# A change to a kernel

A Trainium2 kernel in raw Bass. Each change is traced through the code before it is run; then its result is given, and at the end why.

## The inputs

The reference program's inputs, by name, type and shape:

~~~text
x: float32 [8, 512, 512]
itok_B_0_15: int32 [8]
itok_B_34_63: int32 [8]
fside_Bx16xSxS_0: float32 [8, 16, 512, 512]
itok_B_0_7: int32 [8]
condB_dt: float32 [8]
mask_Bx1xSxS_bk0: bool [8, 1, 512, 512]
L0_cond_down_W: float32 [128, 512]
L0_cond_down_b: float32 [128]
L0_cond_up_W: float32 [512, 128]
L0_cond_up_b: float32 [512]
L0_cond_expert_W: float32 [16, 128, 128]
L0_cond_expert_b: float32 [16, 128]
L0_cond_domain_emb: float32 [16, 128]
L0_cond_ln_gamma: float32 [512]
L0_cond_ln_beta: float32 [512]
L1_cond_W_ada: float32 [512, 1024]
L1_cond_b_ada: float32 [1024]
L1_cond_Wq: float32 [512, 512]
L1_cond_bq: float32 [512]
L1_cond_Wk: float32 [512, 512]
L1_cond_bk: float32 [512]
L1_cond_Wv: float32 [512, 512]
L1_cond_bv: float32 [512]
L1_cond_Wo: float32 [512, 512]
L1_cond_bo: float32 [512]
L1_cond_W1: float32 [512, 2048]
L1_cond_b1: float32 [2048]
L1_cond_W2: float32 [2048, 512]
L1_cond_b2: float32 [512]
L1_cond_g2: float32 [512]
L1_cond_beta2: float32 [512]
L2_cond_Wi: float32 [8, 512, 2048]
L2_cond_bi: float32 [8, 2048]
L2_cond_Wo: float32 [8, 2048, 512]
L2_cond_bo: float32 [8, 512]
L2_cond_gamma: float32 [8, 512]
L2_cond_beta: float32 [8, 512]
L3_cond_A_grid: float32 [2, 512, 512]
L3_cond_B_grid: float32 [3, 512, 512]
~~~

## The kernel

This version passes the check below. Parts that the changes do not touch are left out, as marked.

~~~python
import math
from contextlib import ExitStack
import numpy as np
import concourse.bass as bass
from concourse import mybir
ALU = mybir.AluOpType
ACT = mybir.ActivationFunctionType
F32 = mybir.dt.float32
F16 = mybir.dt.float16
# ... lines 10 to 16 stand in the diff
T = S // P
C = D // P
NE0, A = 16, 128
H, HD = 16, 32
G = H // 4
FF = 2048
NF = FF // P
NE2 = 8
WS = 256.0
# ... lines 26 to 29 left out
class Banks:
    def __init__(self, order, unsignalled=()):
        self.uses = [0] * 8
        self.place = {}
        last = {bank: key for key, bank in order}
        self.first, seen = {}, set()
        for key, bank in order:
            self.first[key] = bank not in seen
            seen.add(bank)
            self.place[key] = (bank, self.uses[bank], last[bank])
            self.uses[bank] += key[0] not in unsignalled
            last[bank] = key
def rsqrt_steps(dve, link, v, y, a, seed_bits, v_bits, fused=True):
    link(dve.tensor_scalar(seed_bits, v_bits, -0.5, RSQRT_SEED, ALU.mult, ALU.add))
    for _ in range(3):
        link(dve.tensor_tensor(a, y, y, ALU.mult))
        if not fused:
            link(dve.tensor_tensor(a, a, v, ALU.mult))
            link(dve.tensor_scalar(a, a, -0.5, 1.5, ALU.mult, ALU.add))
            link(dve.tensor_tensor(y, a, y, ALU.mult))
            continue
# ... lines 51 to 103 stand in the diff
            return ctx.enter_context(nc.sbuf_tensor(name, shape, dt))
        def sem(name):
            return ctx.enter_context(nc.semaphore(name))
        wq, wk, wv, wo = ([sb(f"w{n}_{h}", [P, C, D], F16) for h in ("hi", "lo")] for n in "qkvo")
        wdown = [sb(f"wdown_{h}", [P, C, A], F16) for h in ("hi", "lo")]
        wup = [sb(f"wup_{h}", [P, D], F16) for h in ("hi", "lo")]
        wexp = [sb(f"wexp_{h}", [P, A], F16) for h in ("hi", "lo")]
        ident = sb("ident", [P, P], F32)
        ident_bf = sb("ident_bf", [P, P], BF16)
        down_b = sb("down_b", [P, 1], F32)
        bq, bk, bv = (sb(f"b{n}", [P, C], F32) for n in "qkv")
# ... lines 115 to 121 left out
        exp_raw = sb("exp_raw", [P, A], F32)
        exp_eff = sb("exp_eff", [P, A], F32)
        exp_vec = sb("exp_vec", [P, 2], F32)
        exp_bias = sb("exp_bias", [P, 1], F32)
# ... lines 126 to 155 stand in the diff
        freq = sb("freq", [P, 2], F32)
        ang = sb("ang", [P, C, B], F32)
        turns = sb("turns", [P, C, B], F32)
        emb = sb("emb", [P, C, B], F32)
        w_ada = bias[:, :, :, :].rearrange("p n t s -> p n (t s)")
        b_ada = x1[0:B, 0:2, :].rearrange("p t d -> p (t d)")
        rows = x1[0:B, 2:4, :].rearrange("p t d -> p (t d)")
# ... lines 163 to 168 left out
        psum = [ctx.enter_context(nc.psum_tensor(f"bank{i}", [P, S], F32)) for i in range(8)]
        full = [sem(f"bank{i}_full") for i in range(8)]
        raw_in = [sem(f"raw{i}_in") for i in range(2)]
# ... lines 172 to 180 left out
        bias_in = [sem(f"bias{i}_in") for i in range(NB)]
# ... lines 182 to 194 left out
        rows_ready = sem("ada_rows_ready")
        rows_out = sem("ada_rows_out")
        pool_chain = sem("pool_chain")
# ... lines 198 to 209 stand in the diff
        rstd_ready = sem("rstd_ready")
        gained = sem("gained")
        scaled0 = sem("scaled0")
        ln0_ready = sem("ln0_ready")
        scaled1 = sem("scaled1")
# ... lines 215 to 221 stand in the diff
        ctx_ready = sem("ctx_ready")
        ctx_hi = sem("ctx_hi")
        ctx_split = sem("ctx_split")
        x2_ready = sem("x2_ready")
        x2_out = sem("x2_out")
# ... lines 227 to 234 stand in the diff
            for s in BEGUN[name]:
                eng.sem_inc(s, 1)
# ... lines 237 to 244 stand in the diff
            bank, _, last = banks.place[key]
            signal, per, k = read_by(last)
            if last[0] == "S":
                k += last[1] * T
            if last[0] == "T":
                k += last[1] * T // 2
            pe.wait_ge(signal, base.get(signal, 0) + it * per + (0 if banks.first[key] else k + 1))
            return psum[bank]
        def arrived(eng, it, key):
            bank, before, _ = banks.place[key]
            eng.wait_ge(full[bank], it * banks.uses[bank] + before + 1)
            return psum[bank]
        def full_of(key):
            return full[banks.place[key][0]]
        FIRST = [("xT", c) for c in range(C)] + [("down",), ("expert",)] + [("up", t) for t in range(T)]
        FIRST += [("x1T", c) for c in range(C)]
        FIRST_BANK = {key: i if i < 6 else i - 6 for i, key in enumerate(FIRST)}
        def before_it(it):
            return 0 if it is None else it + 1
        def l0_tile(eng, it, key):
            if it is None:
                eng.wait_ge(first_full, FIRST.index(key) + 1)
                return psum[FIRST_BANK[key]]
            return arrived(eng, it, key)
        WEIGHTS = [("down_WT", wdown), ("up_WT", wup), ("Wq", wq), ("Wk", wk), ("Wv", wv), ("Wo", wo)]
# ... lines 270 to 276 stand in the diff
            n = tile.shape[-1] * (tile.shape[1] if len(tile.shape) == 3 else 1)
            v = raw[:, i % 2, :, :].rearrange("p t s -> p (t s)")[:, 0:n]
            return v.rearrange("p (c n) -> p c n", c=tile.shape[1]) if len(tile.shape) == 3 else v
        @block.sync
        def _(sp):
# ... lines 282 to 294 left out
            def load_weight(i):
# ... lines 296 to 298 left out
                src = a[name]
                if len(hi.shape) == 3 and name != "down_WT":
                    src = src.rearrange("(c p) n -> p c n", p=P)
                sp.dma_start(raw_view(i, hi), src).then_inc(raw_in[i % 2], 16)
# ... lines 303 to 306 left out
            load_expert(slice(0, 1))
            for dst, src in VECS:
                sp.dma_start(dst, src).then_inc(vec_in, 16)
# ... lines 310 to 315 left out
            sp.dma_start(ada_rows, rows).then_inc(rows_out, 16)
            sp.wait_ge(rows_out, 16)
            load_ada(0)
            load_weight(4)
            load_weight(5)
            with sp.Fori(0, B) as it:
# ... lines 322 to 329 stand in the diff
                sp.wait_ge(x1b_ready, it * T + T)
                sp.wait_ge(x1_hi, it * C + C)
                load_x(nxt)
                sp.wait_ge(x1_ready, it * T + T)
                load_expert(bass.ds(nxt, 1))
# ... lines 335 to 347 stand in the diff
        def _(pool):
            pool.memset(ident[:, :], 0.0).then_inc(ident_set, 1)
            pool.wait_ge(ident_set, 1)
            pool.affine_select(out=ident[:, :], in_=ident[:, :], compare_op=ALU.not_equal, fill=1.0, base=0,
                               pattern=[[-1, P]], channel_multiplier=1).then_inc(ident_set, 1)
            pool.wait_ge(ident_set, 2)
            pool.tensor_copy(ident_bf[:, :], ident[:, :]).then_inc(ident_set, 1)
# ... lines 355 to 360 left out
            def rstd_of_norm(base, q, which):
                def link(ins):
                    pool_link(base, ins)
                    pool.sem_inc(pool_carrier, 1)
                pool.wait_ge(stats_ready, q * (2 * T) + (which + 1) * T)
                pool.sem_inc(pool_carrier, 1)
# ... lines 367 to 376 left out
                l0_tile(pool, it, ("xT", C - 1))
# ... lines 378 to 400 left out
            with pool.Fori(0, B) as it:
                pool.wait_ge(x2_out, 1 + it * 64)
# ... lines 403 to 407 left out
        def _(pe):
            begin(pe, "tensor")
            pe.wait_ge(ident_set, 3)
            def three(out, w, x, first, last):
                pe.matmul(out, w[0], x[0], start=first, stop=False)
                pe.matmul(out, w[0], x[1], start=False, stop=False)
                return pe.matmul(out, w[1], x[0], start=False, stop=last)
            def transposes(bank, c):
                for t in range(T):
                    mm = pe.transpose(bank[:, t * P:(t + 1) * P], xin[:, t, c * P:(c + 1) * P], ident[:, :])
                return mm
            def l0_products(it, key):
                q = before_it(it)
                name, i = key[0], key[-1]
                bank = psum[FIRST_BANK[key]] if it is None else claim(pe, it, key)
                if name == "xT":
                    pe.wait_ge(x_in, q * 16 + 16)
                    mm = transposes(bank, i)
                if name == "x1T":
                    pe.wait_ge(x1_ready, q * T + T)
                    mm = transposes(bank, i)
                if name == "down":
                    pe.wait_ge(xT_split, q * C + C)
                    for c in range(C):
                        mm = three(bank[:, :], [w[:, c, :] for w in wdown], [x[:, c, :] for x in xT], c == 0, c == C - 1)
                if name == "expert":
                    pe.wait_ge(expert_ready, q + 1)
                    pe.wait_ge(g_split, q + 1)
                    mm = three(bank[:, :], [w[:, :] for w in wexp], hT, True, True)
                if name == "up":
                    pe.wait_ge(e_split, q + 1)
                    mm = three(bank[:, :], [x[:, i * P:(i + 1) * P] for x in hT], [w[:, :] for w in wup], True, True)
                mm.then_inc(first_full if it is None else full_of(key), 1)
# ... lines 441 to 446 left out
            for i in range(2):
                for c in range(C):
                    mm = pe.matmul(psum[6 + i][0:B, :], emb[:, c, :], w_ada[:, c, i * D:(i + 1) * D],
                                   start=(c == 0), stop=(c == C - 1))
                mm.then_inc(ada_full, 1)
# ... lines 452 to 454 left out
            with pe.Fori(0, B) as it:
                pe.wait_ge(x1T_split, it * C + C)
                for name, w in (("q", wq), ("k", wk)):
                    for m in range(C):
                        bank = claim(pe, it, (name, m))
                        for c in range(C):
                            mm = three(bank[:, :], [p[:, c, m * P:(m + 1) * P] for p in w],
                                       [x[:, c, :] for x in x1T], c == 0, c == C - 1)
                        mm.then_inc(full_of((name, m)), 1)
                for t in range(T):
                    if t == 2:
                        for c in range(C):
                            l0_products(it, ("xT", c))
                    bank = claim(pe, it, ("v", t))
                    for c in range(C):
                        mm = three(bank[:, :], [x[:, c, t * P:(t + 1) * P] for x in x1T],
                                   [p[:, c, :] for p in wv], c == 0, c == C - 1)
# ... lines 472 to 528 stand in the diff
            def l0_part(it, key):
                q = before_it(it)
                if key[0] == "xT":
                    bank = l0_tile(act, it, key)
                    act.activation(xT[0][:, key[1], :], bank[:, :], ACT.Copy).then_inc(x_hi, 1)
                if key[0] == "x1T":
                    bank = l0_tile(act, it, key)
                    act.activation(x1T[0][:, key[1], :], bank[:, :], ACT.Copy).then_inc(x1_hi, 1)
                if key[0] == "down":
                    bank = l0_tile(act, it, key)
                    act.activation(hid32[:, :], bank[:, :], ACT.Gelu, scale=1.0 / WS, bias=down_b[:, :])\
                        .then_inc(hid_ready, 1)
                if key[0] == "expert":
                    act.wait_ge(expert_ready, q + 1)
                    act.wait_ge(g_split, q + 1)
                    bank = l0_tile(act, it, key)
                    act.activation(hid32[:, :], bank[:, :], ACT.Identity, scale=1.0 / WS, bias=exp_bias[:, :])\
                        .then_inc(hid_ready, 1)
                if key[0] in ("scale0", "scale1"):
                    which, t = int(key[0] == "scale1"), key[1]
                    act.wait_ge(rstd_ready, q * 2 + which + 1)
                    act.activation(xin[:, t, :], xin[:, t, :], ACT.Identity, scale=rstd[:, t:t + 1],
                                   bias=shift[:, t:t + 1]).then_inc(scaled1 if which else scaled0, 1)
            def weight_hi(i):
                hi = WEIGHTS[i][1][0]
                act.wait_ge(raw_in[i % 2], 16 * (i // 2 + 1))
                act.activation(weight_view(hi), raw_view(i, hi), ACT.Copy, scale=WS).then_inc(weights_hi, 1)
# ... lines 556 to 562 left out
            for key in FIRST[:C + 2]:
                l0_part(None, key)
            weight_hi(2)
            weight_hi(3)
            for t in range(T):
                l0_part(None, ("scale0", t))
            for t in range(T):
                l0_part(None, ("scale1", t))
            weight_hi(4)
            weight_hi(5)
            act.wait_ge(weights_split, len(WEIGHTS))
# ... lines 574 to 589 stand in the diff
                            l0_part(it, ("xT", c))
# ... lines 591 to 621 stand in the diff
                    act.wait_ge(x2_ready, 1 + it * T + t + 1)
                    act.dma_start(x2_dram[it, t * P:(t + 1) * P, :], x1[:, t, :]).then_inc(x2_out, 16)
            act.wait_ge(x2_out, 1 + B * 64)
        @block.vector
        def _(dve):
            links = [0]
            def chained(base):
                def link(ins):
                    links[0] += 1
                    ins.then_inc(chain, 1)
                    dve.wait_ge(chain, base + links[0])
# ... lines 633 to 640 left out
            lo, k = ang[:, 0:2, :], turns[:, 0:2, :]
# ... lines 642 to 645 left out
            hi, over = ang[:, 2:4, :], turns[:, 2:4, :]
# ... lines 647 to 658 left out
            def weight_lo(i):
                hi, lo = WEIGHTS[i][1]
                dve.wait_ge(weights_hi, i + 1)
                dve.scalar_tensor_tensor(out=weight_view(lo), in0=raw_view(i, hi), scalar=WS, in1=weight_view(hi),
                                         op0=ALU.mult, op1=ALU.subtract).then_inc(weights_split, 1)
            def l0_part(link, it, part):
# ... lines 665 to 677 left out
                if name == "xT":
                    bank = psum[FIRST_BANK[part] if it is None else banks.place[part][0]]
                    dve.wait_ge(x_hi, q * C + i + 1)
                    dve.tensor_tensor(xT[1][:, i, :], bank[:, :], xT[0][:, i, :], ALU.subtract).then_inc(xT_split, 1)
                if name in ("g", "e"):
                    dve.wait_ge(hid_ready, q * 2 + (1 if name == "g" else 2))
                    link(dve.tensor_copy(hT[0], hid32[:, :]))
                    dve.tensor_tensor(hT[1], hid32[:, :], hT[0], ALU.subtract)\
                        .then_inc(g_split if name == "g" else e_split, 1)
                if name == "y":
                    bank = l0_tile(dve, it, ("up", i))
                    dve.wait_ge(xb_ready, q * T + i + 1)
                    dve.scalar_tensor_tensor(out=xin[:, i, :], in0=bank[:, :], scalar=1.0 / WS, in1=xin[:, i, :],
                                             op0=ALU.mult, op1=ALU.add).then_inc(y_ready, 1)
                if name in ("stats0", "stats1"):
                    dve.wait_ge(y_ready if name == "stats0" else ln0_ready, q * T + i + 1)
                    link(dve.bn_stats(stats[:, i, :], xin[:, i, :]))
                    dve.sem_inc(carrier, 1)
                    dve.bn_aggr(mv[:, i, :], stats[:, i, :]).then_inc(stats_ready, 1)
                if name == "x1T":
                    bank = psum[FIRST_BANK[part] if it is None else banks.place[part][0]]
                    dve.wait_ge(x1_hi, q * C + i + 1)
                    dve.tensor_tensor(x1T[1][:, i, :], bank[:, :], x1T[0][:, i, :], ALU.subtract).then_inc(x1T_split, 1)
# ... lines 701 to 709 left out
            for part in DVE_L0.values():
                l0_part(link, None, part)
                if part == ("stats0", T - 1):
# ... lines 713 to 717 left out
                    dve.tensor_scalar(rows[:, 0:D], rows[:, 0:D], 1.0, None, ALU.add).then_inc(rows_ready, 1)
                if part in (("stats0", T - 1), ("stats1", T - 1)):
                    which = int(part[0] == "stats1")
                    weight_lo(todo.pop(0))
                    if which:
                        dve.wait_ge(ada_in, 16)
                    for t in range(T):
                        dve.wait_ge((scaled0, scaled1)[which], t + 1)
                        dve.tensor_tensor(xin[:, t, :], xin[:, t, :], (ln_g[:, :], ada[:, 0, :])[which], ALU.mult)\
# ... lines 727 to 729 left out
            for c in range(C):
                l0_part(link, None, ("x1T", c))
            before = links[0]
# ... lines 733 to 792 stand in the diff
                    bank = arrived(dve, it, ("wo", t))
                    dve.wait_ge(x1b_ready, it * T + t + 1)
                    dve.scalar_tensor_tensor(out=x1[:, t, :], in0=bank[:, :], scalar=1.0 / WS, in1=x1[:, t, :],
                                             op0=ALU.mult, op1=ALU.add).then_inc(x2_ready, 1)
            assert links[0] == LINKS_A, [0, links[0]]
STEPS = 2 * NF
# ... lines 799 to 807 left out
def ffn_pass(nc, a, x2_dram, out):
    order, ring = [], 0
# ... lines 810 to 823 left out
    banks = Banks(order)
    with ExitStack() as ctx:
        def sb(name, shape, dt):
            return ctx.enter_context(nc.sbuf_tensor(name, shape, dt))
        def sem(name):
            return ctx.enter_context(nc.semaphore(name))
        w1 = [sb(f"w1_{h}", [P, C, FF], F16) for h in ("hi", "lo")]
        w2 = [sb(f"w2_{h}", [P, NF, D], F16) for h in ("hi", "lo")]
        wl = [sb(f"wl_{h}", [P, NW, 2 * D], F16) for h in ("hi", "lo")]
        raw = sb("raw2", [P, 2, 2 * D], F32)
        ident = sb("ident2", [P, P], F32)
# ... lines 835 to 845 left out
        xT = [sb(f"x3T_{h}", [P, C, S], F16) for h in ("hi", "lo")]
        g32 = sb("g32", [P, 2, S], F32)
        gT = [sb(f"g2T_{h}", [P, 4, S], F16) for h in ("hi", "lo")]
# ... lines 849 to 853 left out
        vsp = [sb(f"vsp_{h}", [P, T, D], F16) for h in ("hi", "lo")]
        msp = [sb(f"msp_{h}", [P, T, D], F16) for h in ("hi", "lo")]
# ... lines 856 to 862 left out
        psum = [ctx.enter_context(nc.psum_tensor(f"ffn_bank{i}", [P, S], F32)) for i in range(8)]
        full = [sem(f"ffn_bank{i}_full") for i in range(8)]
# ... lines 865 to 908 left out
        carrier = sem("ffn_wait_carrier")
        block = ctx.enter_context(nc.Block())
        BEGUN = {"vector": (sum_ready, chunk_split, y_done, r_ready, g_split),
                 "gpsimd": (beta_prod,), "scalar": (gelu_ready, out_ready, *out_stored)}
        base = {s: 1 for sems in BEGUN.values() for s in sems}
        base[h2T_split] = C
        def begin(eng, name):
            for s in BEGUN[name]:
                eng.sem_inc(s, 1)
        def claim(pe, it, key):
            bank, _, last = banks.place[key]
            k = last[1]
            signal, per = {"h2T": (h2T_split, C), "x3T": (x3T_split, C), "up": (gelu_ready, STEPS),
                           "L3": (sum_ready, T)}[last[0]]
            pe.wait_ge(signal, base.get(signal, 0) + it * per + (0 if banks.first[key] else k + 1))
            return psum[bank]
        def arrived(eng, it, key):
            bank, before, _ = banks.place[key]
            eng.wait_ge(full[bank], it * banks.uses[bank] + before + 1)
            return psum[bank]
        def full_of(key):
            return full[banks.place[key][0]]
# ... lines 931 to 936 left out
        for c in range(C):
            for half in range(2):
                cols = slice(half * 1024, (half + 1) * 1024)
                PIECES.append((a["W1"][c * P:(c + 1) * P, cols], w1[0][:, c, cols], w1[1][:, c, cols]))
        for k in range(0, NF, 2):
            src = a["W2"][k * P:(k + 2) * P, :].rearrange("(k p) n -> p k n", p=P)
            PIECES.append((src, w2[0][:, k:k + 2, :], w2[1][:, k:k + 2, :]))
        RAWS = [raw[:, 0, :], raw[:, 1, :]]
        RAWS += [v.rearrange("p k d -> p (k d)") for v in (prod[:, 0:2, :], prod[:, 2:4, :], tmp[:, :, :], outt[:, :, :])]
        NR = len(RAWS)
# ... lines 947 to 951 left out
        def stencil_load(sp, it, kind, t):
            rows = slice(t * P, (t + 1) * P)
            if kind == "alpha":
# ... lines 955 to 958 left out
                for i, g in enumerate((0, 2, 4)):
                    sp.dma_start(grid[:, i, :], a["grids"][g, rows, :]).then_inc(alpha_in, 16)
            else:
                into = grid
# ... lines 963 to 966 left out
                if after_loop(it):
                    into = x2n
                for i, g in enumerate((1, 3)):
                    sp.dma_start(into[:, i, :], a["grids"][g, rows, :]).then_inc(beta_in, 16)
        @block.sync
        def _(sp):
            sp.dma_start(idx[:, :], a["idx2"].rearrange("(o b) -> o b", o=1)).then_inc(idx_in, 16)
            sp.dma_start(x2n[:, :, :], x2_dram[0].rearrange("(t p) d -> p t d", p=P)).then_inc(x2_in, 16)
            for dst, src in COLS:
                sp.dma_start(dst, src).then_inc(vec_in, 16)
            sp.dma_start(dmat[:, :, :], a["dmat"]).then_inc(dmat_in, 16)
            sp.dma_start(halo_w[:, :], a["halo"]).then_inc(dmat_in, 16)
            for i, (src, _, _) in enumerate(PIECES):
                if i >= NR:
                    sp.wait_ge(w_split, i - NR + 1)
                sp.dma_start(piece_raw(i), src).then_inc(w_raw_in[i % NR], 16)
            sp.wait_ge(w_split, len(PIECES))
            sp.wait_ge(idx_clipped, 1)
            with sp.Fori(0, B) as it:
                e = sp.value_load(idx[0:1, bass.ds(it, 1)], min_val=0, max_val=NE2 - 1)
                def load_chunk(k):
                    sp.wait_ge(chunk_split, 1 + it * NF + max(0, k - 1))
                    sp.dma_start(raw[:, k % 2, :], a["W_l2"][e, k]).then_inc(chunk_in[k % 2], 16)
# ... lines 990 to 1027 left out
        def beta_products(pool, it, t):
            pool.wait_ge(beta_in, (it * T + t + 1) * 32)
            into, grids = (h2, x2n) if after_loop(it) else (prod, grid)
# ... lines 1031 to 1094 left out
            def three(out, w, x, first, last):
                pe.matmul(out, w[0], x[0], start=first, stop=False)
                pe.matmul(out, w[0], x[1], start=False, stop=False)
                return pe.matmul(out, w[1], x[0], start=False, stop=last)
# ... lines 1099 to 1233 left out
                def link(ins):
                    mark(ins)
                    dve.wait_ge(chain, base + links[0])
# ... lines 1237 to 1398 left out
def four_layers(nc, a, out):
    ada_rows = nc.dram_tensor("ada_rows", (B, 2 * D), F32).ap()
    x2 = nc.dram_tensor("x2_rows", (B, S, D), F32).ap()
# ... lines 1402 to 1423 left out
    half = D // 2
# ... lines 1425 to 1457 left out
~~~

## The check

Each version is built for the chip and then run in the instruction-level simulator with its race detector on. The run must end, and the outputs must be finite and agree with the reference within bounds. A version can fail by a data race, a semaphore race, a deadlock, NaN or inf, wrong values, a read of memory that it has not written, or a refusal by the build. The simulator fills memory that was never written with NaN and refuses most reads of bytes that still belong to an earlier tile.

## Change 1, to the kernel above

~~~diff
--- before.py
+++ after.py
@@ -10,7 +10,7 @@
 BF16 = mybir.dt.bfloat16
 I32 = mybir.dt.int32
 U8 = mybir.dt.uint8
-LINKS_A = 26
+LINKS_A = 18
 LINKS_B = 134
 P = 128
 B, S, D = 8, 512, 512
@@ -51,53 +51,41 @@
         link(dve.scalar_tensor_tensor(out=a, in0=a, scalar=-0.5, in1=v, op0=ALU.mult, op1=ALU.mult))
         link(dve.scalar_tensor_tensor(out=y, in0=a, scalar=1.5, in1=y, op0=ALU.add, op1=ALU.mult))
 HT = H * T
-LAG_T = 5
-LAG_PV = 3
-RING_H = 5
-SLOTS_ALL = HT + 11
-def pv_slot(g, kb):
-    return T * (4 * g + 3) + kb + LAG_T + LAG_PV
-def rinv_slot(g):
-    return 4 * T * (g + 1) + 2
-def groups_before(h):
-    return (h - RING_H) // 4 + 1 if h >= RING_H else 0
-def turn_slot(g):
-    return 4 * T * (g + 1) + 4
-def ctx_slot(g):
-    return pv_slot(g, T - 1) + 1
+NQ = G * T
+SLOTS_ALL = NQ + 4
+NR = 3
+def pv_parts(u):
+    return [(v, kb) for v in range(NQ // 2) for kb in range(T) if 2 * v + 3 + kb // 2 == u]
 PE_L0 = {4: ("expert",)} | {8 + 2 * t: ("up", t) for t in range(T)}
 ACT_L0 = {5: ("expert",)} | {31 + 2 * t: ("scale0", t) for t in range(T)} \
     | {56 + 2 * t: ("scale1", t) for t in range(T)}
 DVE_L0 = {2: ("g",), 6: ("e",)} | {9 + 2 * t: ("y", t) for t in range(T)} \
     | {19 + 2 * t: ("stats0", t) for t in range(T)} | {45 + 2 * t: ("stats1", t) for t in range(T)}
+def extras(table, u):
+    return [table[n] for n in range(T * u, T * u + T) if n in table]
 def attention_slots():
     order, ring = [], 0
-    for n in range(SLOTS_ALL):
-        if n < HT:
-            order.append((("S", n // T, n % T), n % 3))
-        if n in PE_L0:
-            order.append((PE_L0[n], 3 + ring % 3))
+    for u in range(SLOTS_ALL):
+        if u < NQ:
+            order += [(("S", u, i), i) for i in range(4)]
+        for v, kb in pv_parts(u):
+            if v % 2 == 0 and kb == 0:
+                order.append((("ctx", v // 2), 7))
+        keys = [("T", u - 1, i) for i in range(4)] if 0 < u <= NQ else []
+        keys += [("R", g) for g in range(G) if u == 4 * g + 5]
+        for key in keys + extras(PE_L0, u):
+            order.append((key, 4 + ring % 3))
             ring += 1
-        if 0 <= n - LAG_T < HT:
-            m = n - LAG_T
-            order.append((("T", m // T, m % T), 3 + ring % 3))
-            ring += 1
-        for g in range(G):
-            if n == pv_slot(g, 0):
-                order.append((("ctx", g), 6 + g % 2))
-            if n == turn_slot(g):
-                order.append((("R", g), 3 + ring % 3))
-                ring += 1
     return order
 def attention_pass(nc, a, ada_rows, x2_dram):
-    order = [(("q", c), c) for c in range(C)]
-    order += [(("k", c), 4 + c) for c in range(C)]
-    order += [(("v", t), t) for t in range(2)]
-    order += [(("xT", c), 4 + c) for c in range(C)]
-    order += [(("v", t), t) for t in range(2, T)] + [(("down",), 4)]
+    order = [(("q", c), 4 + c) for c in range(C)]
+    order += [(("k", c), c) for c in range(C)]
+    order += [(("v", t), 4 + t) for t in range(2)]
+    order += [(("xT", c), c) for c in range(C)]
+    order += [(("v", t), 4 + t) for t in range(2, T)] + [(("down",), 4)]
     order += attention_slots()
-    order += [(("x1T", c), 3 + c) for c in range(C)]
-    order += [(("wo", t), (0, 1, 2, 7)[t]) for t in range(T)]
+    order += [(("x1T", c), 4 + c) for c in range(C)]
+    order += [(("wo", t), t) for t in range(T)]
     banks = Banks(order, ("ctx",))
     with ExitStack() as ctx:
         def sb(name, shape, dt):
@@ -126,30 +114,25 @@
         xin = sb("xin", [P, T, D], F32)
         x1 = sb("x1", [P, T, D], F32)
         xT = [sb(f"xT_{h}", [P, C, S], F16) for h in ("hi", "lo")]
-        q_st = sb("q_st", [P, H, S], F16)
-        k_st = sb("k_st", [P, H, S], F16)
+        q32 = sb("q32", [P, C, S], F32)
+        k32 = sb("k32", [P, C, S], F32)
         v32 = sb("v32", [P, T, D], F32)
         mask_raw = sb("mask_raw", [P, T, S], U8)
         mask_add = sb("mask_add", [P, T, S], BF16)
         NB = 4
         bias = sb("bias", [P, NB, 2, S], F32)
-        NT = 4
-        negs = sb("negs", [P, NT, S], F32)
-        nmax = sb("nmax", [P, 2, T], F32)
+        tiles = sb("tiles", [P, 4 * NR, S], F32)
+        nmax = sb("nmax", [P, 2, 4], F32)
         rsum = sb("rsum", [P, T, H], F32)
         rinv = sb("rinv", [P, T, 4], F32)
         rinv_x = sb("rinv_x", [P, T, P], F32)
         rinv_T = sb("rinv_T", [P, S], F32)
         ctx32 = sb("ctx32", [P, S], F32)
-        prob = sb("prob", [P, 2, T, S], F32)
-        pT = sb("pT", [P, RING_H, T, S], F32)
-        qT, kT = ([pT[:, w, 2 * h:2 * h + 2, :].rearrange("p t s -> p (t s)").bitcast(F16)
-                   .rearrange("p (c s) -> p c s", c=C) for h in range(2)] for w in range(2))
+        pT = sb("pT", [P, 2, 4, T, 2 * P], F32)
         hid32 = rinv_T
         hT = [ctx32[:, h * D // 2:(h + 1) * D // 2].bitcast(F16) for h in range(2)]
-        f32t = negs
-        raw = prob
-        x1T = [prob[:, 0, 2 * h:2 * h + 2, :].rearrange("p t s -> p (t s)").bitcast(F16)
+        raw = tiles[:, 0:8, :].rearrange("p (w t) s -> p w t s", w=2)
+        x1T = [tiles[:, 4 + 2 * h:6 + 2 * h, :].rearrange("p t s -> p (t s)").bitcast(F16)
                .rearrange("p (c s) -> p c s", c=C) for h in range(2)]
         steps_i = sb("steps_i", [P, B], I32)
         steps = sb("steps", [P, B], F32)
@@ -198,12 +181,11 @@
         pool_carrier = sem("pool_wait_carrier")
         xT_split = sem("xT_split")
         x1T_split = sem("x1T_split")
-        f32_ready = sem("f32_ready")
+        q32_ready = sem("q32_ready")
+        k32_ready = sem("k32_ready")
         g_split = sem("g_split")
         e_split = sem("e_split")
-        qk_split = sem("qk_split")
         v32_ready = sem("v32_ready")
-        qk_stacked = sem("qk_stacked")
         xb_ready = sem("xb_ready")
         y_ready = sem("y_ready")
         scored = sem("scored")
@@ -215,7 +197,7 @@
         x1_ready = sem("x1_ready")
         x1b_ready = sem("x1b_ready")
         prob_ready = sem("prob_ready")
-        pT_ready = [sem("pT_even_ready"), sem("pT_odd_ready")]
+        pT_ready = [sem("pT_even_ready_by_act"), sem("pT_odd_ready_by_dve")]
         pv_done = sem("pv_done")
         rinv_ready = sem("rinv_ready")
         rinv_T_ready = sem("rinv_T_ready")
@@ -227,8 +209,8 @@
         chain = sem("dve_chain")
         carrier = sem("wait_carrier")
         block = ctx.enter_context(nc.Block())
-        BEGUN = {"vector": (x2_ready, pT_ready[0], ctx_ready, scored, ctx_split),
-                 "scalar": (x2_out, prob_ready, pT_ready[1], v32_ready), "tensor": (pv_done,)}
+        BEGUN = {"vector": (x2_ready, pT_ready[1], ctx_ready, scored, ctx_split),
+                 "scalar": (x2_out, prob_ready, pT_ready[0], v32_ready), "tensor": (pv_done,)}
         base = {s: 1 for sems in BEGUN.values() for s in sems}
         base |= {xT_split: C, hid_ready: 2, y_ready: T, x1T_split: C}
         def begin(eng, name):
@@ -237,8 +219,8 @@
         def read_by(key):
             name, k = key[0], key[-1] if len(key) > 1 else 0
             return {"xT": (xT_split, C, k), "down": (hid_ready, 2, 0), "expert": (hid_ready, 2, 1),
-                    "up": (y_ready, T, k), "x1T": (x1T_split, C, k), "q": (f32_ready, 8, k),
-                    "k": (f32_ready, 8, 4 + k), "v": (v32_ready, T, k), "S": (scored, H * T, k),
+                    "up": (y_ready, T, k), "x1T": (x1T_split, C, k), "q": (q32_ready, C, k),
+                    "k": (k32_ready, C, k), "v": (v32_ready, T, k), "S": (scored, H * T, k),
                     "T": (pT_ready[k % 2], H * T // 2, k // 2), "R": (rinv_T_ready, G, k),
                     "ctx": (ctx_ready, G, k), "wo": (x2_ready, T, k)}[name]
         def claim(pe, it, key):
@@ -270,7 +252,6 @@
         VECS = [(down_b[:, :], a["down_b"]), (bq[:, :], a["bq"]), (bk[:, :], a["bk"]), (bv[:, :], a["bv"]),
                 (up_b[:, :], a["up_b"].partition_broadcast(P)), (ln_g[:, :], a["ln_g"].partition_broadcast(P)),
                 (ln_b[:, :], a["ln_b"].partition_broadcast(P)), (bo[:, :], a["bo"].partition_broadcast(P))]
-        SLOTS = [(0, 0, 0), (1, 1, 0), (2, 0, 1)]
         def weight_view(tile):
             return tile[:, :, :] if len(tile.shape) == 3 else tile[:, :]
         def raw_view(i, tile):
@@ -322,8 +303,8 @@
                 nxt = (it + 1) % B
                 def load_bias(n):
                     sp.wait_ge(scored, 1 + it * (T * H) + max(0, 2 * (n - NB) + 2))
-                    h, j = n // 2, n % 2
-                    src = a["bias"][it, h, j * 2 * P:(j + 1) * 2 * P, :].rearrange("(t p) s -> p t s", p=P)
+                    u, h = n // 2, 4 * (n // 8) + 2 * (n % 2)
+                    src = a["bias"][it, h:h + 2, (u % T) * P:(u % T + 1) * P, :].rearrange("h p s -> p h s")
                     sp.dma_start(bias[:, n % NB, :, :], src).then_inc(bias_in[n % NB], 16)
                 for n in range(NB):
                     load_bias(n)
@@ -335,13 +316,6 @@
                 load_ada(nxt)
                 sp.wait_ge(mask_ready, it * 1 + 1)
                 load_mask(nxt)
-                for which, (parts, stack) in enumerate(((qT, q_st), (kT, k_st))):
-                    sp.wait_ge(qk_split, it * 2 * C + (which + 1) * C)
-                    for i in range(4):
-                        for slot in SLOTS:
-                            sp.dma_start(
-                                stack[32 * slot[0]:32 * slot[0] + 32, :, :].rearrange("p (c i) s -> p i c s", i=4)[:, i],
-                                parts[slot[1 + which]][32 * i:32 * i + 32, :, :]).then_inc(qk_stacked, 16)
                 for n in range(NB, 2 * H):
                     load_bias(n)
         @block.gpsimd
@@ -472,57 +446,72 @@
                     mm.then_inc(full_of(("v", t)), 1)
                 l0_products(it, ("down",))
                 pe.wait_ge(mask_ready, it * 1 + 1)
-                pe.wait_ge(qk_stacked, it * 384 + 384)
-                for n in range(SLOTS_ALL):
-                    if n < HT:
-                        h, j = n // T, n % T
-                        bank = claim(pe, it, ("S", h, j))
+                pe.wait_ge(q32_ready, it * C + C)
+                pe.wait_ge(k32_ready, it * C + C)
+                def scores(u):
+                    g, j = u // T, u % T
+                    for i in range(4):
+                        bank = claim(pe, it, ("S", u, i))
                         pe.matmul(bank[:, :], ident_bf[:, :], mask_add[:, j, :], start=True, stop=False)
-                        pe.matmul(bank[:, :], q_st[0:96, h, j * P:(j + 1) * P], k_st[0:96, h, :],
-                                  start=False, stop=True).then_inc(full_of(("S", h, j)), 1)
-                    if n in PE_L0:
-                        l0_products(it, PE_L0[n])
-                    if 0 <= n - LAG_T < HT:
-                        h, j = (n - LAG_T) // T, (n - LAG_T) % T
-                        if j == 0:
-                            pe.wait_ge(prob_ready, 1 + it * HT + T * (h + 1))
-                        bank = claim(pe, it, ("T", h, j))
-                        for t in range(T):
-                            mm = pe.transpose(bank[:, t * P:(t + 1) * P], prob[:, h % 2, t, j * P:(j + 1) * P],
-                                              ident[:, :])
-                        mm.then_inc(full_of(("T", h, j)), 1)
+                    for i in range(4):
+                        rows = slice(HD * i, HD * i + HD)
+                        pe.matmul(psum[i][:, :], q32[rows, g, j * P:(j + 1) * P], k32[rows, g, :],
+                                  start=False, stop=True).then_inc(full[i], 1)
+                def values(v, kb):
+                    g = v // 2
+                    if kb == 0:
+                        if v % 2 == 0:
+                            claim(pe, it, ("ctx", g))
+                        pe.wait_ge(v32_ready, 1 + it * T + T)
+                        for half in range(2):
+                            pe.wait_ge(pT_ready[half], 1 + it * (HT // 2) + 4 * v + 4)
+                    cols = slice((v % 2) * 2 * P, (v % 2) * 2 * P + 2 * P)
+                    for i in range(4):
+                        h = 4 * g + i
+                        mm = pe.matmul(psum[7][HD * i:HD * i + HD, cols], v32[:, kb, h * HD:(h + 1) * HD],
+                                       pT[:, v % 2, i, kb, :], start=kb == 0, stop=kb == T - 1)
+                    if kb == T - 1:
+                        mm.then_inc(pv_done, 1)
+                def turn(u, i):
+                    pe.wait_ge(prob_ready, 1 + it * HT + 4 * u + i + 1)
+                    bank = claim(pe, it, ("T", u, i))
+                    for t in range(T):
+                        mm = pe.transpose(bank[:, t * P:(t + 1) * P], tiles[:, 4 * (u % NR) + i, t * P:(t + 1) * P],
+                                          ident[:, :])
+                    mm.then_inc(full_of(("T", u, i)), 1)
+                def out_products(c):
+                    pe.wait_ge(ctx_split, 1 + it * G + c + 1)
+                    for t in range(T):
+                        if c == 0:
+                            claim(pe, it, ("wo", t))
+                        mm = three(psum[t][:, :], [x[:, c, t * P:(t + 1) * P] for x in xT],
+                                   [p[:, c, :] for p in wo], c == 0, c == C - 1)
+                        if c == C - 1:
+                            mm.then_inc(full_of(("wo", t)), 1)
+                for u in range(SLOTS_ALL):
+                    if u < NQ:
+                        scores(u)
+                    if u == NQ + 1:
+                        out_products(0)
+                        out_products(1)
+                    for v, kb in pv_parts(u):
+                        values(v, kb)
+                    if 0 < u <= NQ:
+                        for i in range(4):
+                            turn(u - 1, i)
                     for g in range(G):
-                        for kb in range(T):
-                            if n != pv_slot(g, kb):
-                                continue
-                            key = ("ctx", g)
-                            if kb == 0:
-                                claim(pe, it, key)
-                                pe.wait_ge(v32_ready, 1 + it * T + T)
-                            bank = psum[banks.place[key][0]]
-                            pe.wait_ge(pT_ready[kb % 2], 1 + it * (HT // 2) + 2 * (4 * g + 3) + kb // 2 + 1)
-                            for i in range(4):
-                                h = 4 * g + i
-                                mm = pe.matmul(bank[HD * i:HD * i + HD, :], v32[:, kb, h * HD:(h + 1) * HD],
-                                               pT[:, h % RING_H, kb, :], start=kb == 0, stop=kb == T - 1)
-                            if kb == T - 1:
-                                mm.then_inc(pv_done, 1)
-                        if n == turn_slot(g):
+                        if u == 4 * g + 5:
                             bank = claim(pe, it, ("R", g))
                             pe.wait_ge(rinv_ready, it * G + g + 1)
                             for t in range(T):
                                 mm = pe.transpose(bank[:, t * P:(t + 1) * P], rinv_x[:, t, :], ident[:, :])
                             mm.then_inc(full_of(("R", g)), 1)
+                    for key in extras(PE_L0, u):
+                        l0_products(it, key)
+                out_products(2)
                 for c in range(C):
                     l0_products(it, ("x1T", c))
-                into = [claim(pe, it, ("wo", t)) for t in range(T)]
-                for c in range(C):
-                    pe.wait_ge(ctx_split, 1 + it * G + c + 1)
-                    for t in range(T):
-                        mm = three(into[t][:, :], [x[:, c, t * P:(t + 1) * P] for x in xT],
-                                   [p[:, c, :] for p in wo], c == 0, c == C - 1)
-                        if c == C - 1:
-                            mm.then_inc(full_of(("wo", t)), 1)
+                out_products(3)
         @block.scalar
         def _(act):
             begin(act, "scalar")
@@ -574,16 +563,10 @@
             for c in range(C):
                 l0_part(None, ("x1T", c))
             with act.Fori(0, B) as it:
-                def to_f32(n, key, scale, bias_ap):
-                    bank = arrived(act, it, key)
-                    if n >= 2:
-                        act.wait_ge(qk_split, it * 2 * C + n - 1)
-                    act.activation(f32t[:, n % 2, :], bank[:, :], ACT.Identity, scale=scale, bias=bias_ap)\
-                        .then_inc(f32_ready, 1)
                 for m in range(C):
-                    to_f32(m, ("q", m), 1.0 / (WS * math.sqrt(HD)), bq[:, m:m + 1])
-                for m in range(C):
-                    to_f32(C + m, ("k", m), 1.0 / WS, bk[:, m:m + 1])
+                    bank = arrived(act, it, ("q", m))
+                    act.activation(q32[:, m, :], bank[:, :], ACT.Identity, scale=1.0 / (WS * math.sqrt(HD)),
+                                   bias=bq[:, m:m + 1]).then_inc(q32_ready, 1)
                 for t in range(T):
                     if t == 2:
                         for c in range(C):
@@ -591,31 +574,34 @@
                     bank = arrived(act, it, ("v", t))
                     act.activation(v32[:, t, :], bank[:, :], ACT.Copy, scale=1.0 / WS).then_inc(v32_ready, 1)
                 l0_part(it, ("down",))
-                for n in range(SLOTS_ALL):
-                    if 0 <= n - LAG_T < HT:
-                        h, j = (n - LAG_T) // T, (n - LAG_T) % T
-                        if j % 2:
-                            bank = arrived(act, it, ("T", h, j))
-                            act.wait_ge(pv_done, 1 + it * G + groups_before(h))
-                            act.activation(pT[:, h % RING_H, j, :], bank[:, :], ACT.Copy).then_inc(pT_ready[1], 1)
-                    if n < HT:
-                        h, j = n // T, n % T
-                        act.wait_ge(scored, 1 + it * HT + n + 1)
-                        act.activation(prob[:, h % 2, j, :], negs[:, j % NT, :], ACT.Exp, scale=-1.0,
-                                       bias=nmax[:, h % 2, j:j + 1],
-                                       accum_out=rsum[:, j, h:h + 1]).then_inc(prob_ready, 1)
-                    if n in ACT_L0:
-                        l0_part(it, ACT_L0[n])
-                    for g in range(G):
-                        if n == turn_slot(g) + 1:
-                            bank = arrived(act, it, ("R", g))
-                            act.wait_ge(ctx_ready, 1 + it * G + g)
-                            act.wait_ge(e_split, it + 2)
-                            act.activation(rinv_T[:, :], bank[:, :], ACT.Copy).then_inc(rinv_T_ready, 1)
-                        if n == ctx_slot(g):
-                            act.wait_ge(ctx_ready, 1 + it * G + g + 1)
-                            act.activation(xT[0][:, g, :], ctx32[:, :], ACT.Identity, bias=bv[:, g:g + 1])\
-                                .then_inc(ctx_hi, 1)
+                def evacuate(u, i):
+                    bank = arrived(act, it, ("T", u, i))
+                    act.wait_ge(pv_done, 1 + it * (NQ // 2) + max(0, u // 2 - 1))
+                    act.activation(pT[:, (u // 2) % 2, i, :, (u % 2) * P:(u % 2 + 1) * P],
+                                   bank[:, :].rearrange("p (t q) -> p t q", t=T), ACT.Copy).then_inc(pT_ready[0], 1)
+                for u in range(SLOTS_ALL):
+                    for i in range(4):
+                        n = 4 * u + i
+                        if u < NQ:
+                            tile = tiles[:, 4 * (u % NR) + i, :]
+                            h, j = 4 * (u // T) + i, u % T
+                            act.wait_ge(scored, 1 + it * HT + n + 1)
+                            act.activation(tile, tile, ACT.Exp, scale=-1.0, bias=nmax[:, u % 2, i:i + 1],
+                                           accum_out=rsum[:, j, h:h + 1]).then_inc(prob_ready, 1)
+                        if i % 2 == 0 and 0 < u <= NQ:
+                            evacuate(u - 1, i)
+                        if n in ACT_L0:
+                            l0_part(it, ACT_L0[n])
+                        for g in range(G):
+                            if u == 4 * g + 7 and i == 0:
+                                act.wait_ge(ctx_ready, 1 + it * G + g + 1)
+                                act.activation(xT[0][:, g, :], ctx32[:, :], ACT.Identity, bias=bv[:, g:g + 1])\
+                                    .then_inc(ctx_hi, 1)
+                            if u == 4 * g + 5 and i == 3:
+                                bank = arrived(act, it, ("R", g))
+                                act.wait_ge(ctx_ready, 1 + it * G + g)
+                                act.wait_ge(e_split, it + 2)
+                                act.activation(rinv_T[:, :], bank[:, :], ACT.Copy).then_inc(rinv_T_ready, 1)
                 for c in range(C):
                     l0_part(it, ("x1T", c))
                 for t in range(T):
@@ -733,60 +719,55 @@
             with dve.Fori(0, B) as it:
                 links[0] = 0
                 link = chained(it * LINKS_A + before)
-                def split_f32(k, hi, lo, signal):
-                    dve.wait_ge(f32_ready, it * 8 + k + 1)
-                    src = f32t[:, k % 2, :]
-                    link(dve.tensor_copy(hi, src))
-                    dve.tensor_tensor(lo, src, hi, ALU.subtract).then_inc(signal, 1)
                 dve.wait_ge(mask_in, it * 16 + 16)
                 dve.tensor_scalar(mask_add[:, :, :], mask_raw[:, :, :], NEG, None, ALU.mult).then_inc(mask_ready, 1)
-                for m in range(C):
-                    split_f32(m, qT[0][:, m, :], qT[1][:, m, :], qk_split)
                 l0_part(link, it, ("expert_weights",))
                 for m in range(C):
-                    split_f32(C + m, kT[0][:, m, :], kT[1][:, m, :], qk_split)
+                    bank = arrived(dve, it, ("k", m))
+                    dve.tensor_scalar(k32[:, m, :], bank[:, :], 1.0 / WS, bk[:, m:m + 1], ALU.mult, ALU.add)\
+                        .then_inc(k32_ready, 1)
                 for c in range(C):
                     l0_part(link, it, ("xT", c))
-                for n in range(SLOTS_ALL):
+                for u in range(SLOTS_ALL):
+                    for i in range(4):
+                        n = 4 * u + i
+                        if u < NQ:
+                            half = n // 2
+                            bank = arrived(dve, it, ("S", u, i))
+                            if i % 2 == 0:
+                                dve.wait_ge(bias_in[half % NB], (it * (2 * H // NB) + half // NB + 1) * 16)
+                            dve.sem_inc(carrier, 1)
+                            dve.tensor_tensor_reduce(tiles[:, 4 * (u % NR) + i, :], bank[:, :], bias[:, half % NB, i % 2, :],
+                                                     -1.0, 3.0e38, ALU.add, ALU.min, nmax[:, u % 2, i:i + 1])\
+                                .then_inc(scored, 1)
+                        if n in DVE_L0:
+                            l0_part(link, it, DVE_L0[n])
+                    if 0 < u <= NQ:
+                        for i in (1, 3):
+                            bank = arrived(dve, it, ("T", u - 1, i))
+                            v = (u - 1) // 2
+                            dve.wait_ge(pv_done, 1 + it * (NQ // 2) + max(0, v - 1))
+                            dve.tensor_copy(pT[:, v % 2, i, :, ((u - 1) % 2) * P:((u - 1) % 2 + 1) * P],
+                                            bank[:, :].rearrange("p (t q) -> p t q", t=T)).then_inc(pT_ready[1], 1)
                     for g in range(G):
-                        if n == rinv_slot(g):
-                            dve.wait_ge(prob_ready, 1 + it * HT + 4 * T * (g + 1))
+                        if u == 4 * g + 4:
+                            dve.wait_ge(prob_ready, 1 + it * HT + 16 * (g + 1))
                             link(dve.reciprocal(rinv[:, :, :], rsum[:, :, 4 * g:4 * g + 4]))
                             dve.tensor_copy(rinv_x[:, :, :].rearrange("p t (i d) -> p t i d", d=HD),
                                             rinv[:, :, :].unsqueeze(3).to_broadcast([P, T, 4, HD]))\
                                 .then_inc(rinv_ready, 1)
-                        if n == ctx_slot(g):
-                            bank = psum[banks.place["ctx", g][0]]
-                            dve.wait_ge(pv_done, 1 + it * G + g + 1)
+                        if u == 4 * g + 6:
+                            dve.wait_ge(pv_done, 1 + it * (NQ // 2) + 2 * g + 2)
                             dve.wait_ge(rinv_T_ready, it * G + g + 1)
                             dve.wait_ge(ctx_split, 1 + it * G + g)
-                            dve.tensor_tensor(ctx32[:, :], bank[:, :], rinv_T[:, :], ALU.mult)\
+                            dve.tensor_tensor(ctx32[:, :], psum[7][:, :], rinv_T[:, :], ALU.mult)\
                                 .then_inc(ctx_ready, 1)
-                        if n == ctx_slot(g) + 1:
+                        if u == 4 * g + 7:
                             dve.wait_ge(ctx_hi, it * G + g + 1)
                             dve.wait_ge(ctx_ready, 1 + it * G + g + 1)
                             dve.scalar_tensor_tensor(out=xT[1][:, g, :], in0=ctx32[:, :], scalar=bv[:, g:g + 1],
                                                      in1=xT[0][:, g, :], op0=ALU.add, op1=ALU.subtract)\
                                 .then_inc(ctx_split, 1)
-                    if n < HT:
-                        h, j = n // T, n % T
-                        half = n // 2
-                        bank = arrived(dve, it, ("S", h, j))
-                        if j % 2 == 0:
-                            dve.wait_ge(bias_in[half % NB], (it * (2 * H // NB) + half // NB + 1) * 16)
-                        dve.wait_ge(prob_ready, 1 + it * HT + max(0, n - NT + 1))
-                        dve.sem_inc(carrier, 1)
-                        dve.tensor_tensor_reduce(negs[:, j % NT, :], bank[:, :], bias[:, half % NB, j % 2, :],
-                                                 -1.0, 3.0e38, ALU.add, ALU.min, nmax[:, h % 2, j:j + 1])\
-                            .then_inc(scored, 1)
-                    if n in DVE_L0:
-                        l0_part(link, it, DVE_L0[n])
-                    if 0 <= n - LAG_T < HT:
-                        h, j = (n - LAG_T) // T, (n - LAG_T) % T
-                        if j % 2 == 0:
-                            bank = arrived(dve, it, ("T", h, j))
-                            dve.wait_ge(pv_done, 1 + it * G + groups_before(h))
-                            dve.tensor_copy(pT[:, h % RING_H, j, :], bank[:, :]).then_inc(pT_ready[0], 1)
                 for c in range(C):
                     l0_part(link, it, ("x1T", c))
                 for t in range(T):
~~~

### Trace

1. The diff in order.
- LINKS_A goes from 26 to 18.
- The slot tables are rebuilt: NQ = 16, SLOTS_ALL = 20, NR = 3, `pv_parts`, `extras`. PE_L0, ACT_L0 and DVE_L0 keep their numbers.
- `attention_slots`: S on banks 0-3, ctx on 7, T, R and L0 keys on the ring 4-6.
- `attention_pass` order: q 4-7, k 0-3, v 4-7, xT 0-3, x1T 4-7, wo 0-3.
- Buffers: q_st, k_st, negs and prob go; q32, k32 and tiles come; pT is reshaped; raw and x1T alias tiles.
- Semaphores: f32_ready, qk_split and qk_stacked go; q32_ready and k32_ready come; the begun pT_ready entries swap owners; `read_by` follows.
- Sync: bias halves follow (u, head pair); the stacking DMAs go.
- PE: scores by 32-row slices, values in 256-column halves, turns, split output products.
- ACT: q evacuation, in-place exp, even T tiles.
- DVE: k evacuation, scores into tiles, odd T tiles after the slot's inner loop.

2. Is LINKS_A right? The removed `split_f32` had one link per call, and it ran 4 + 4 times. 26 - 8 = 18. The reciprocal link still runs once per g, at u = 4, 8, 12, 16. The constant agrees.

3. Space per partition. Removed: q_st 16 KiB, k_st 16, negs 8, prob 16, pT 40, in all 96 KiB. Added: q32 8, k32 8, tiles 24, pT 32, in all 72 KiB. nmax stays at 8 floats. The total shrinks, so no space refusal arises here.

4. Do banks and counts agree for S? The key is ("S", u, i), and `claim` computes k = i + 4u. DVE increments `scored` in the order n = 4u + i. For u = 1, i = 0 the last key is S(0,0), so PE waits for scored >= 1 + it*64 + 1, the first score read. For u = 15, i = 3, the last key is S(14,3), k = 59. Each S signals `full[i]`, which is its placed bank. Consistent.

5. Are the score operands legal? q32 and k32 slices start at partitions 0, 32, 64, 96, both on the same rows, and each lands in a separate bank i. The Trainium skill's tensor engine page matches row tiles to those start partitions. Four row tiles in four banks do not share a bank. The mask matmul into bank i and the row matmul into bank i are separate in issue order; nothing here fails a rule stated for equal modes.

6. Does starting the second half of ctx spoil the first? `pv_parts(3)` gives (0,0),(0,1); u = 4 gives (0,2),(0,3); u = 5 gives (1,0),(1,1). Group v = 0 has finished before `start` on v = 1. The Trainium skill's PSUM page says the flag clears bits, not data, so the finished columns 0-255 stay. Column tiles lie at 32i in bank 7. This closes.

7. The ring, by hand. u = 0 adds no keys: no T, and `extras(PE_L0, 0)` looks at n = 0..3 and finds none. At u = 1 the keys are T(0,0) -> bank 4, T(0,1) -> 5, T(0,2) -> 6, T(0,3) -> 4, then `extras(PE_L0, 1)` finds n = 4, so ("expert",) has ring = 4 -> bank 4 + 4 % 3 = 5. Its predecessor in bank 5 is T(0,1).

8. What does PE wait for at that expert product? `l0_products` first does `claim(pe, it, key)`. last = ("T", 0, 1) and `read_by` gives `pT_ready[1]`, per 32, k = 1 // 2 = 0, plus 0*T//2 = 0. The key is not first in its bank, since q1 and v1 used bank 5. So at it = 0 PE waits for pT_ready[1] >= 1 + 0 + 1 = 2. Count 1 comes from `begin(dve, ...)`. Count 2 must come from DVE's evacuation of T(0,1).

9. When does DVE issue that evacuation? In u = 1 it runs `for i in range(4)` with scores and `if n in DVE_L0: l0_part(...)`; only after that loop comes `for i in (1, 3)` with `arrived(dve, it, ("T", u - 1, i))`. DVE_L0 has `6: ("e",)`, and n = 6 is u = 1, i = 2. Hence e precedes both odd evacuations. Is e able to finish first? Its printed line is `dve.wait_ge(hid_ready, q * 2 + 2)`. The assignment of q in DVE's `l0_part` is left out; the base entry `hid_ready: 2`, one prologue pass of down and expert, matches q = it + 1 in the loop. At it = 0 it needs 4. Prologue down and expert give 2, the loop's down gives 3, the loop's expert activation gives 4.

10. Who gives 4? ACT at n = 5, u = 1, i = 1: `l0_part(it, ("expert",))` waits for `l0_tile(act, it, key)`, which is `arrived` on full[5] for the expert. That increment is attached to PE's expert product, behind the claim of step 8. ACT's wait also precedes its evacuation of T(0,2).

11. Could another path raise pT_ready[1] to 2? Only the DVE `tensor_copy` for odd i increments it; ACT increments pT_ready[0]. The other claims before it are satisfiable: T(0,3) claims bank 4 after T(0,0), and ACT evacuates (0,0) at u = 1, i = 0, before its own expert wait. That lets PE reach the expert claim. The old ordering evacuated at each n, so an odd-numbered tile was not behind a whole slot; the new grouping creates this cycle:
- PE expert waits for DVE T(0,1).
- DVE T(0,1) is behind DVE e.
- DVE e waits for ACT expert.
- ACT expert waits for PE expert.
Each engine's waits stand in its own instruction order, so none can be passed.

12. Does something fail earlier? DVE's g at n = 2 needs hid_ready 3, from down on bank 4. PE issues down before the scores, so g finishes. The q and k evacuations wait for full on 4-7 and 0-3. q claims bank 4 against x1T_split's base C = 4, met by the prologue. k claims bank 0 against x2_ready >= 1, and PE has already waited for x1T_split, which follows the prologue's up reads.

13. Is there a race over tiles before the stop? x1T lies in tiles 4-7. DVE's first write there is u = 1, after full of S(1,0), which PE issues after all q, k and v products; matmuls complete in order. Tiles 0-3 at u = 0 are raw's old bytes, whose weight reads end in the prologue. In-place exp waits for `scored`. pT's first writes have no earlier reader in this iteration. No race shows.

14. Later places, briefly. wo claims banks 0-3 after S(15,i); x1T 3 claims bank 7 against ctx_ready of g = 3, due at DVE u = 18, and PE gives the last pv_done at u = 18. These are consistent but not reached.

15. Weighing: the cycle of steps 7-11 holds on every schedule and in the first trip, u = 1. No build refusal, race or bad value was found ahead of it. The unprinted q assignment is the only link inferred, and the base table supports it. The forecast is that the run stops with PE, ACT and DVE waiting on each other.

Verdict before the run: it deadlocks (chance of passing: 3 in 100).

### Result

The version deadlocked.

~~~text
DeadlockException: Deadlock detected!
simulate(): machine quiescent with 7 timeline(s) still parked — deadlock:
  Core 0: DVE waits for ACT, ACT waits for PE, PE waits for DVE.
  The program has branches, so an instruction said to be still to come may never run.
  Core 0: DVE is stuck at I-3151 (TensorCopy, kernel.py:670): hid_ready (Sem130) is 3 and must be >= 4. ACT I-2310 (Activation, kernel.py:528) adds 1 on each pass of its loop, and ACT is stuck in that loop at I-2353; 1 more instruction would add to it.
  Core 0: ACT is stuck at I-2353 (Activation, kernel.py:534): bank5_full (Sem105) is 3 and must be >= 4. PE I-930 (Matmult, kernel.py:388) adds 1 on each pass of its loop, and PE is stuck in that loop at I-1194; 26 more instructions would add to it.
  Core 0: PE is stuck at I-1194 (RegisterAlu, just before kernel.py:386): pT_odd_ready_by_dve (Sem159) is 1 and must be >= 2. DVE I-3165 (TensorCopy, kernel.py:750) would add 1, but comes 8 instructions after I-3151, where DVE is stuck; 31 more instructions would add to it.
  Core 0: SP is stuck at I-7098 (FusedRegOps, just before kernel.py:308): scored (Sem149) is 8 and must be >= 9. DVE I-7234 (ISA, kernel.py:740) adds 1 on each pass of its loop, and DVE is stuck in that loop at I-3151; 63 more instructions would add to it.
  Core 0: PL is stuck at I-585 (EventSemaphore, just before kernel.py:341): stats_ready (Sem127) is 8 and must be >= 12. DVE I-3275 (BNStatsAggregate, kernel.py:682) would add 1, but comes 80 instructions after I-3151, where DVE is stuck; 7 more instructions would add to it.
~~~

## Trying a fix

Step 11 of the trace names this cycle. In the message, DVE needs `hid_ready` 4, ACT needs `bank5_full` 4, and PE needs `pT_odd_ready_by_dve` 2. Steps 7 to 10 supply the links. The y parts repeat the slip: `("up", 0)` follows T(1,1) in bank 4.

~~~diff
--- before.py
+++ after.py
@@ -741,6 +741,4 @@
                                                      -1.0, 3.0e38, ALU.add, ALU.min, nmax[:, u % 2, i:i + 1])\
                                 .then_inc(scored, 1)
-                        if n in DVE_L0:
-                            l0_part(link, it, DVE_L0[n])
                     if 0 < u <= NQ:
                         for i in (1, 3):
@@ -750,4 +748,6 @@
                             dve.tensor_copy(pT[:, v % 2, i, :, ((u - 1) % 2) * P:((u - 1) % 2 + 1) * P],
                                             bank[:, :].rearrange("p (t q) -> p t q", t=T)).then_inc(pT_ready[1], 1)
+                    for part in extras(DVE_L0, u):
+                        l0_part(link, it, part)
                     for g in range(G):
                         if u == 4 * g + 4:
~~~

DVE now evacuates both odd T tiles of a slot before any part that may wait for PE's products at the end of that slot. That frees the expert product and `up` 0 to 3. The parts keep their order, so the 18 links and all counts stay, and no space is added. The main risk is a later fault that the stop hid: row-tiled scores, the split context bank or the aliases of `tiles` after the first slots. Chance of passing: 77 in 100.

The patched version passed the check.

The run confirms that moving DVE's parts behind both odd copies of their slot ends the stop, and that no later fault shows in this check; the patched version was not run on a chip. The patch cures the fault and keeps the change's tables, banks and buffers. It gives up the placing of those parts between single scores of a slot. The y cycle was not run by itself.

## Why change 1 failed

The deciding rule comes from the code and the message: waits on one engine are met in its own order, so the read that frees a bank must not stand behind work that waits for the bank's next claimant.

Before the change, the expert product was issued at n = 4, before the first T at n = 5, and tiles were evacuated at each n. The same cyclic waits would hang a chip.

The trace in hindsight. The forecast was right. Steps 7 to 11 decided it, and the message prints all three edges. Step 9 inferred q from the base entry because DVE's assignment is left out; the printed threshold of 4 settles that. The trace did not follow up 0 at u = 2, where the same pattern recurs. Step 13 found no race over tiles and step 14 called the later claims consistent. The failing run stopped at u = 1 and could not test the later places; the patched version ran to its end with the race detector on and reported nothing there.

To carry over. When a change moves or groups evacuations, compute for each bank claim that they free who reads the previous tenant, and check that this read does not stand behind work waiting for the claimant, directly or through another engine.
